# A change to a kernel

A Trainium2 kernel in raw Bass. Each change is traced through the code before it is run; then its result is given, and at the end why.

## The inputs

The reference program's inputs, by name, type and shape:

~~~text
dense_ctx: float32 [1024, 16]
ids: int32 [1024, 39]
tbl_0: float32 [125000, 16]
tbl_1: float32 [1000, 16]
tbl_2: float32 [1250, 16]
tbl_3: float32 [12500, 16]
tbl_4: float32 [1000, 16]
tbl_5: float32 [12500, 16]
tbl_6: float32 [125000, 16]
tbl_7: float32 [1000, 16]
tbl_8: float32 [125000, 16]
tbl_9: float32 [125000, 16]
tbl_10: float32 [12500, 16]
tbl_11: float32 [12500, 16]
tbl_12: float32 [1000, 16]
tbl_13: float32 [125000, 16]
tbl_14: float32 [1250, 16]
tbl_15: float32 [1250, 16]
tbl_16: float32 [12500, 16]
tbl_17: float32 [125000, 16]
tbl_18: float32 [125000, 16]
tbl_19: float32 [1250, 16]
tbl_20: float32 [1000, 16]
tbl_21: float32 [12500, 16]
tbl_22: float32 [125000, 16]
tbl_23: float32 [1250, 16]
tbl_24: float32 [12500, 16]
tbl_25: float32 [125000, 16]
tbl_26: float32 [12500, 16]
tbl_27: float32 [1000, 16]
tbl_28: float32 [1000, 16]
tbl_29: float32 [125000, 16]
tbl_30: float32 [1250, 16]
tbl_31: float32 [12500, 16]
tbl_32: float32 [125000, 16]
tbl_33: float32 [1250, 16]
tbl_34: float32 [1250, 16]
tbl_35: float32 [12500, 16]
tbl_36: float32 [1250, 16]
tbl_37: float32 [1250, 16]
tbl_38: float32 [125000, 16]
W_top1: float32 [272, 512]
b_top1: float32 [512]
W_top2: float32 [512, 256]
b_top2: float32 [256]
W_top3: float32 [256, 1]
L0_rec_W0: float32 [1521, 128]
L0_rec_W1: float32 [2496, 128]
L0_rec_W2: float32 [2496, 128]
L0_rec_b0: float32 [128]
L0_rec_b1: float32 [128]
L0_rec_b2: float32 [128]
~~~

## The kernel

This version passes the check below. Lines that stand in the diff are not repeated here, as marked.

~~~python
from contextlib import ExitStack
import concourse.bass as bass
from concourse import mybir
F32 = mybir.dt.float32
I32 = mybir.dt.int32
U32 = mybir.dt.uint32
ALU = mybir.AluOpType
ACT = mybir.ActivationFunctionType
AX = mybir.AxisListType
P = 128
B, F, D, L = 1024, 39, 16, 128
H = L // 2
NB = B // P
HD = D // 2
N = HD * P
BK = 512
NBK = N // BK
NST = 2 * NB
K = 3
SH = (F + 1) // 2
T0 = -(-SH // K)
# ... lines 22 to 40 stand in the diff
    w0_rows = nc.dram_tensor("w0_rows", [XR, F, L], F32, kind="Internal").ap()
    with ExitStack() as ctx:
        def sb(name, shape, dt=F32):
# ... lines 44 to 136 stand in the diff
            sp.dma_start(w0_cols[:, 0:F, :], w0v).then_inc(w0_copied, 16)
# ... lines 138 to 143 stand in the diff
                sp.dma_start(bias1[0:H, :], b1v[H:L, :]).then_inc(small_loaded, 16)
                sp.dma_start(bias1[H:L, :], b1v[0:H, :]).then_inc(small_loaded, 16)
                sp.dma_start(bias2[:, :], b2.rearrange("(l o) -> l o", o=1)).then_inc(small_loaded, 16)
# ... lines 147 to 323 stand in the diff
                    act.wait_ge(top_done, g + 1)
                    relu(hid1[:, m, n * BK:(n + 1) * BK], ps[g // 2][:, (g % 2) * BK:(g % 2 + 1) * BK],
                         bt1[:, m:m + 1], top_read)
                    g += 1
            for n in range(NBK):
                for m in range(M2 // P):
                    act.wait_ge(top_done, g + 1)
                    relu(hid2[:, m, n * BK:(n + 1) * BK], ps[(g % 8) // 2][:, (g % 2) * BK:(g % 2 + 1) * BK],
                         bt2[:, m:m + 1], top_read)
                    g += 1
            for n in range(NBK):
                act.wait_ge(top_done, g + 1)
                nc.scalar.activation(y[:, n * BK:(n + 1) * BK], ps[(g % 8) // 2][0:1, (g % 2) * BK:(g % 2 + 1) * BK],
                                     ACT.Copy).then_inc(top_read, 1)
# ... lines 338 to 406 stand in the diff
                        mm = nc.tensor.matmul(bank(g), w[:, m * P:(m + 1) * P], v[:, n * BK:(n + 1) * BK],
                                              start=(q == 0), stop=(q == len(parts) - 1))
                    mm.then_inc(top_done, 1)
                    g += 1
            for n in range(NBK):
                pe.wait_ge(top_read, (n + 1) * (M1 // P))
                for m in range(M2 // P):
                    if g - 8 >= (n + 1) * (M1 // P):
                        pe.wait_ge(top_read, g - 7)
                    for q in range(M1 // P):
                        mm = nc.tensor.matmul(bank(g), wt2[:, q, m * P:(m + 1) * P], hid1[:, q, n * BK:(n + 1) * BK],
                                              start=(q == 0), stop=(q == M1 // P - 1))
                    mm.then_inc(top_done, 1)
                    g += 1
            for n in range(NBK):
                pe.wait_ge(top_read, NBK * M1 // P + (n + 1) * (M2 // P))
                for q in range(M2 // P):
                    mm = nc.tensor.matmul(bank(g)[0:1, :], wt3[:, q:q + 1], hid2[:, q, n * BK:(n + 1) * BK],
                                          start=(q == 0), stop=(q == M2 // P - 1))
                mm.then_inc(top_done, 1)
                g += 1
_TBL = [f"tbl_{f}" for f in range(F)]
_INS = (["dense_ctx", "ids"] + _TBL + ["W_top1", "b_top1", "W_top2", "b_top2", "W_top3"]
        + ["L0_rec_W0", "L0_rec_W1", "L0_rec_W2", "L0_rec_b0", "L0_rec_b1", "L0_rec_b2"])
def kernel(**inputs):
    import numpy as _np
    import concourse.bacc as _bacc
    from concourse import mybir as _mybir
    from concourse.bass_utils import run_bass_kernel_spmd as _run
    nc = _bacc.Bacc("TRN2", target_bir_lowering=False, num_devices=1)
    arrays, aps = {}, {}
    for name in _INS:
        a = _np.ascontiguousarray(inputs[name])
        arrays[f"in_{name}_dram"] = a
        aps[name] = nc.dram_tensor(f"in_{name}_dram", a.shape, _mybir.dt.from_np(a.dtype), kind="ExternalInput").ap()
    out = nc.dram_tensor("out_0_dram", (B, 1), F32, kind="ExternalOutput").ap()
    args = [aps["dense_ctx"], aps["ids"], [aps[n] for n in _TBL]] + [aps[n] for n in _INS[2 + F:]]
    cin_tower(nc, *args, out)
    r = _run(nc, [arrays], core_ids=[0])
    return r.results[0]["out_0_dram"]
~~~

## The check

Each version is built for the chip and then run in the instruction-level simulator with its race detector on. The run must end, and the outputs must be finite and agree with the reference within bounds. A version can fail by a data race, a semaphore race, a deadlock, NaN or inf, wrong values, a read of memory that it has not written, or a refusal by the build. The simulator fills memory that was never written with NaN and refuses most reads of bytes that still belong to an earlier tile. The race detector takes semaphore waits and drains, with what follows from them, as order. Queue order serves between TensorE's matmuls and transposes, except in the row-tile case below; on another engine it does not order a compute instruction's write after an earlier compute instruction's read, whatever the distance. It also counts as data races, when nothing orders them, two engines on one PSUM bank and 32-partition quadrant, reads included; two matmuls from different row tiles of one tiling mode into one bank and quadrant; and two Pool instructions in which different Q7 cores both read or both write the same 16 partitions, the cores being counted from each operand's start partition. A wait on an engine's compute instruction covers its earlier compute instructions. Most reads of SBUF or PSUM bytes last written under another tensor's name are refused, padding included.

## Change 1, to the kernel above

~~~diff
--- before.py
+++ after.py
@@ -22,19 +22,59 @@
 R0 = K * F
 XR = F + T0 * K - 1
 T1 = -(-F // 2)
-RING = 5
 DN = 16
 M1, M2 = 512, 256
-HEAD = T0 + T1
+F32R = mybir.dt.float32r
+KINDS0 = "FDFFDFF"
+KINDS1 = "".join("G" if t % 2 == 0 else "D" if t % 6 == 3 else "F" for t in range(T1))
+KINDS = {0: KINDS0, 1: KINDS1, 2: KINDS1}
 ROUND = T0 + 2 * T1
 PAIR = 2 * ROUND
+HEAD = T0 + T1
+ROUND_KINDS = KINDS[0] + KINDS[2] + KINDS[1]
+HEAD_KINDS = KINDS[0] + KINDS[1]
+PAIR_KINDS = ROUND_KINDS + ROUND_KINDS
+LAST_KINDS = ROUND_KINDS + KINDS[2]
+RING = 4
+SPLIT_RING = 3
+XS_RING = 3
+LAG_SUB = 2
+LAG_READ = 3
+def kind(kinds, i):
+    return kinds[i] if i >= 0 else HEAD_KINDS[i + HEAD]
+def splits(kinds, i, which="DG"):
+    if i >= 0:
+        return sum(k in which for k in kinds[:i + 1])
+    return -sum(k in which for k in HEAD_KINDS[i + 1 + HEAD:])
+def total(which, j):
+    return sum(k in which for k in HEAD_KINDS) + j * sum(k in which for k in PAIR_KINDS)
 def slot(i):
     return i % RING if i >= 0 else (PAIR + i) % RING
+def split_slot(kinds, i):
+    n = splits(kinds, i) - 1
+    return n % SPLIT_RING if n >= 0 else (splits(PAIR_KINDS, PAIR - 1) + n) % SPLIT_RING
 def before(i):
     m = i - 1
     while slot(m) != slot(i):
         m -= 1
     return m
+def split_before(kinds, i):
+    m = i - 1
+    while m >= -HEAD and (kind(kinds, m) == "F" or split_slot(kinds, m) != split_slot(kinds, i)):
+        m -= 1
+    return m if m >= -HEAD else None
+def start(j):
+    return HEAD + PAIR * j
+def rows1(t):
+    return P if 2 * t + 1 < F else H
+def which_tile(kinds, i):
+    if i < 0:
+        i += HEAD
+        return (0, i) if i < T0 else (1, i - T0)
+    if kinds is LAST_KINDS and i >= ROUND:
+        return 2, i - ROUND
+    i %= ROUND
+    return (0, i) if i < T0 else (2, i - T0) if i < T0 + T1 else (1, i - T0 - T1)
 def cin_tower(nc, dense, ids, tables, w_top1, b_top1, w_top2, b_top2, w_top3, w0, w1, w2, b0, b1, b2, out):
     xT = nc.dram_tensor("xT", [NB, 2, XR, N], F32, kind="Internal").ap()
     w0_cols = nc.dram_tensor("w0_cols", [F, XR, L], F32, kind="Internal").ap()
@@ -44,93 +84,144 @@
             return ctx.enter_context(nc.sbuf_tensor(name, shape, dt))
         def sem(name):
             return ctx.enter_context(nc.semaphore(name))
-        ps = [ctx.enter_context(nc.psum_tensor(n, [P, N], F32)) for n in ("cur0", "cur1", "cur2", "spare")]
-        cur0, cur1, cur2, spare = ps
+        curA, curB, h1, h2 = [ctx.enter_context(nc.psum_tensor(n, [P, N], F32)) for n in ("curA", "curB", "h1", "h2")]
         ident = sb("ident", [P, P])
         idx = sb("idx", [P, F], I32)
         emb = sb("emb", [P, F * D])
-        xc = sb("xc", [F, 2, N])
+        dn = sb("dn", [P, NB, DN])
+        xc = sb("xc", [F, N])
         xk = sb("xk", [R0, N])
-        xs = sb("xs", [R0, T0, N])
+        xs = sb("xs", [R0, XS_RING, N])
         xr = sb("xr", [P, T1, N])
         z = sb("z", [P, RING, N])
-        h1 = sb("h1", [P, N])
-        h2 = sb("h2", [P, N])
+        zh = sb("zh", [P, SPLIT_RING, N], F32R)
+        zl = sb("zl", [P, SPLIT_RING, N], F32R)
         direct = sb("direct", [P, N])
         last = sb("last", [P, N])
-        w0s = sb("w0s", [P, T0, L])
-        w1s = sb("w1s", [P, T1, L])
-        w2s = sb("w2s", [P, T1, L])
+        zA = sb("zA", [P, B])
+        zB = sb("zB", [P, B])
+        sumA = sb("sumA", [P, P])
+        sumB = sb("sumB", [P, P])
         bias0 = sb("bias0", [P, 1])
         bias1 = sb("bias1", [P, 1])
         bias2 = sb("bias2", [P, 1])
-        zA = sb("zA", [P, B])
-        zB = sb("zB", [P, B])
-        zC = sb("zC", [DN, B])
-        sumA = sb("sumA", [P, P])
-        sumB = sb("sumB", [P, P])
-        w0t = z[:, 0, 0:T0 * L].rearrange("p (t l) -> p t l", t=T0)
-        dn = z[:, 1, 0:NB * DN].rearrange("p (j c) -> p j c", j=NB)
+        bt1 = sb("bt1", [P, M1 // P])
+        bt2 = sb("bt2", [P, M2 // P])
+        wt3 = sb("wt3", [P, M2 // P])
+        wf = {n: sb(f"wf{n}", [P, KINDS[n].count("F"), L]) for n in KINDS}
+        wh = {n: sb(f"wh{n}", [P, len(KINDS[n]) - KINDS[n].count("F"), L], F32R) for n in KINDS}
+        wl = {n: sb(f"wl{n}", [P, len(KINDS[n]) - KINDS[n].count("F"), L], F32R) for n in KINDS}
+        def full_at(n, t):
+            return KINDS[n][:t].count("F")
+        def split_at(n, t):
+            return t - full_at(n, t)
+        per = N // L
+        stage = {0: xr[:, 0:1, :].rearrange("p a (t l) -> p (a t) l", l=L)[:, 0:T0, :],
+                 1: xr[:, 2:2 + -(-T1 // per), :].rearrange("p a (t l) -> p (a t) l", l=L)[:, 0:T1, :],
+                 2: xr[:, 5:5 + -(-T1 // per), :].rearrange("p a (t l) -> p (a t) l", l=L)[:, 0:T1, :]}
+        w0t = xr[:, 1:2, :].rearrange("p a (t l) -> p (a t) l", l=L)[:, 0:T0, :]
+        emb1 = zB[:, 0:F * D]
         hid1 = xr[:, 0:M1 // P, :]
         hid2 = xr[:, 4:4 + M2 // P, :]
         y = xr[0:1, 6, :]
-        wA = sb("wA", [P, M1])
-        wB = sb("wB", [P, M1])
-        wC = sb("wC", [DN, M1])
-        wt2 = sb("wt2", [P, M1 // P, M2])
-        wt3 = sb("wt3", [P, M2 // P])
-        bt1 = sb("bt1", [P, M1 // P])
-        bt2 = sb("bt2", [P, M2 // P])
+        wA = xr[:, 7, 0:M1]
+        wB = xr[:, 7, M1:2 * M1]
+        wC = xr[0:DN, 8, 0:M1]
+        wt2 = xr[:, 9, :].rearrange("p (k n) -> p k n", n=M2)
+        zC = xr[0:DN, 10, :]
+        TOP_SLOTS = 11
         ident_zeroed = sem("ident_zeroed")
         ident_ready = sem("ident_ready")
         idx_loaded = sem("idx_loaded")
         gathered = sem("gathered")
+        emb_copied = sem("emb_copied")
         small_loaded = sem("small_loaded")
         weights_loaded = sem("weights_loaded")
         w0_copied = sem("w0_copied")
         w0_zeroed = sem("w0_zeroed")
         w0_loaded = sem("w0_loaded")
-        w0_ready = sem("w0_ready")
+        w0_summed = sem("w0_summed")
+        w_hi = sem("w_hi")
+        w_lo = sem("w_lo")
         transposed = sem("transposed")
         xc_copied = sem("xc_copied")
-        xT_written = sem("xT_written")
-        xs_loaded = sem("xs_loaded")
+        xT_written = [sem(f"xT_written{h}") for h in range(2)]
+        xk_loaded = sem("xk_loaded")
+        xs_loaded = [sem(f"xs_loaded{r}") for r in range(XS_RING)]
         xr_loaded = [sem(f"xr_loaded{q}") for q in range(T1 // 2)]
         z_ready = sem("z_ready")
+        hi_ready = sem("hi_ready")
+        lo_dve = sem("lo_dve")
+        lo_pool = sem("lo_pool")
         z_used = sem("z_used")
-        evac0 = sem("evac0")
-        evac1 = sem("evac1")
-        evac2 = sem("evac2")
+        read0 = sem("read0")
+        read1 = sem("read1")
+        read2 = sem("read2")
         sum_done = sem("sum_done")
         add_done = sem("add_done")
+        top_loaded = sem("top_loaded")
         dense_turned = sem("dense_turned")
         dense_copied = sem("dense_copied")
         top_done = sem("top_done")
         top_read = sem("top_read")
         out_written = sem("out_written")
         block = ctx.enter_context(nc.Block())
-        def first_tile(j):
-            return HEAD + PAIR * j
         @block.gpsimd
         def _(pool):
+            def load_ids(b):
+                pool.dma_start(idx[:, :], ids[bass.ds(b * P, P), :]).then_inc(idx_loaded, 16)
+            def gather(f, to):
+                nc.gpsimd.indirect_dma_start(
+                    out=to[:, f * D:(f + 1) * D], out_offset=None, in_=tables[f],
+                    in_offset=bass.IndirectOffsetOnAxis(ap=idx[:, f:f + 1].bitcast(U32), axis=0),
+                ).then_inc(gathered, 16)
+            def subtract(kinds, j, i):
+                if kind(kinds, i) == "G":
+                    r = rows1(which_tile(kinds, i)[1])
+                    q = split_slot(kinds, i)
+                    pool.wait_ge(hi_ready, total("DG", j) + splits(kinds, i))
+                    nc.gpsimd.tensor_tensor(zl[0:r, q, :], z[0:r, slot(i), :], zh[0:r, q, :],
+                                            ALU.subtract).then_inc(lo_pool, 1)
+            load_ids(0)
             nc.gpsimd.memset(ident[:], 1.0).then_inc(ident_zeroed, 1)
+            pool.wait_ge(idx_loaded, 16)
+            for f in range(F):
+                gather(f, emb)
             pool.wait_ge(ident_zeroed, 1)
             nc.gpsimd.affine_select(out=ident[:], in_=ident[:], compare_op=ALU.is_equal, fill=0.0, base=0,
                                     pattern=[[-1, P]], channel_multiplier=1).then_inc(ident_ready, 1)
-            def gather(j):
-                pool.dma_start(idx[:, :], ids[bass.ds(j * P, P), :]).then_inc(idx_loaded, 16)
-                pool.wait_ge(idx_loaded, 16 * (j + 1))
-                pool.nop(nofuse=True)
-                for f in range(F):
-                    nc.gpsimd.indirect_dma_start(
-                        out=emb[:, f * D:(f + 1) * D], out_offset=None, in_=tables[f],
-                        in_offset=bass.IndirectOffsetOnAxis(ap=idx[:, f:f + 1].bitcast(U32), axis=0),
-                    ).then_inc(gathered, 16)
-            gather(0)
-            with pool.Fori(1, NB) as j:
-                pool.wait_ge(gathered, 16 * F * j)
-                pool.wait_ge(transposed, 4 * j)
-                gather(j)
+            pool.wait_ge(gathered, 16 * F)
+            load_ids(1)
+            pool.wait_ge(idx_loaded, 32)
+            f = 0
+            while f < F - T1:
+                gather(f, emb1)
+                f += 1
+            for i in range(-HEAD, 0):
+                if i >= -T1:
+                    gather(f, emb1)
+                    f += 1
+                subtract(PAIR_KINDS, 0, i)
+            def turn(kinds, j, gathers):
+                f = 0
+                first, step = 22, (PAIR - 26) / F
+                for i in range(len(kinds)):
+                    subtract(kinds, j, i)
+                    if gathers and i == first:
+                        pool.wait_ge(gathered, 16 * F * (j + 2))
+                        pool.wait_ge(transposed, 4 * (j + 2))
+                        load_ids(j + 2)
+                    if gathers and i == first + 1:
+                        pool.wait_ge(idx_loaded, 16 * (j + 3))
+                        pool.nop(nofuse=True)
+                    while gathers and f < F and i >= first + 1 + f * step:
+                        gather(f, emb)
+                        f += 1
+                assert not gathers or f == F
+            with pool.Fori(0, NB - 2) as j:
+                turn(PAIR_KINDS, j, True)
+            turn(PAIR_KINDS, NB - 2, False)
+            turn(LAST_KINDS, NB - 1, False)
         @block.sync
         def _(sp):
             w0v = w0.rearrange("(f g) l -> f g l", f=F)
@@ -138,6 +229,13 @@
             sp.dma_start(w0_cols[:, F:XR, :], w0v[:, 0:XR - F, :]).then_inc(w0_copied, 16)
             sp.dma_start(w0_rows[0:F, :, :], w0v).then_inc(w0_copied, 16)
             sp.dma_start(w0_rows[F:XR, :, :], w0v[0:XR - F, :, :]).then_inc(w0_copied, 16)
+            full = P * (T1 - 1)
+            for w, n, cols in ((w1, 1, ((0, H, H), (H, 0, H))), (w2, 2, ((0, 0, L),))):
+                for to, fr, m in cols:
+                    sp.dma_start(stage[n][:, 0:T1 - 1, to:to + m],
+                                 w[0:full, fr:fr + m].rearrange("(t p) l -> p t l", p=P)).then_inc(weights_loaded, 16)
+                    sp.dma_start(stage[n][0:H, T1 - 1, to:to + m],
+                                 w[full:full + H, fr:fr + m]).then_inc(weights_loaded, 16)
             with nc.allow_non_contiguous_dma(reason="a few small columns"):
                 sp.dma_start(bias0[:, :], b0.rearrange("(l o) -> l o", o=1)).then_inc(small_loaded, 16)
                 b1v = b1.rearrange("(l o) -> l o", o=1)
@@ -147,177 +245,243 @@
                 sp.dma_start(bt1[:, :], b_top1.rearrange("(m p) -> p m", p=P)).then_inc(small_loaded, 16)
                 sp.dma_start(bt2[:, :], b_top2.rearrange("(m p) -> p m", p=P)).then_inc(small_loaded, 16)
                 sp.dma_start(wt3[:, :], w_top3.rearrange("(m p) o -> p (m o)", p=P)).then_inc(small_loaded, 16)
-                sp.dma_start(dn, dense.rearrange("(j p) c -> p j c", p=P)).then_inc(small_loaded, 16)
+                sp.dma_start(dn[:, :, :], dense.rearrange("(j p) c -> p j c", p=P)).then_inc(small_loaded, 16)
             sp.wait_ge(w0_copied, 64)
-            sp.wait_ge(w0_zeroed, 2)
+            sp.wait_ge(w0_zeroed, 1)
             for t in range(T0):
                 for k in range(K):
                     s = K * t + k
                     if s < SH:
                         cols = bass.AP(w0_cols.tensor, s * L, [[(XR + 1) * L, F], [1, L]])
-                        sp.dma_start(w0s[k:R0:K, t, :], cols).then_inc(w0_loaded, 16)
+                        sp.dma_start(stage[0][k:R0:K, t, :], cols).then_inc(w0_loaded, 16)
                     if 0 < s < SH:
                         rows = bass.AP(w0_rows.tensor, s * F * L, [[(F + 1) * L, F], [1, L]])
                         sp.dma_start(w0t[k:R0:K, t, :], rows).then_inc(w0_loaded, 16)
-            full = P * (T1 - 1)
-            for w, ws, cols in ((w1, w1s, ((0, H, H), (H, 0, H))), (w2, w2s, ((0, 0, L),))):
-                for to, fr, n in cols:
-                    sp.dma_start(ws[:, 0:T1 - 1, to:to + n],
-                                 w[0:full, fr:fr + n].rearrange("(t p) l -> p t l", p=P)).then_inc(weights_loaded, 16)
-                    sp.dma_start(ws[0:H, T1 - 1, to:to + n],
-                                 w[full:full + H, fr:fr + n]).then_inc(weights_loaded, 16)
-            def load_xs(j, half):
+            def load_xk(b, half):
                 for k in range(K):
-                    src = bass.AP(xT.tensor, (2 * j + half) * XR * N + k * N, [[N, F], [K * N, T0], [1, N]])
-                    sp.dma_start(xs[k:R0:K, :, :], src).then_inc(xs_loaded, 16)
-                    src = bass.AP(xT.tensor, (2 * j + half) * XR * N, [[N, F], [1, N]])
-                    sp.dma_start(xk[k:R0:K, :], src).then_inc(xs_loaded, 16)
-            def load_xr(q, j, half):
+                    src = bass.AP(xT.tensor, (2 * b + half) * XR * N, [[N, F], [1, N]])
+                    sp.dma_start(xk[k:R0:K, :], src).then_inc(xk_loaded, 16)
+            def load_xs(t, b, half):
+                for k in range(K):
+                    src = bass.AP(xT.tensor, ((2 * b + half) * XR + K * t + k) * N, [[N, F], [1, N]])
+                    sp.dma_start(xs[k:R0:K, t % XS_RING, :], src).then_inc(xs_loaded[t % XS_RING], 16)
+            def load_xr(q, b, half):
                 for par in range(2):
                     n = 2 if 4 * q + 2 + par < F else 1
-                    src = bass.AP(xT.tensor, (2 * j + half) * XR * N + (4 * q + par) * N,
-                                  [[0, H], [2 * N, n], [1, N]])
+                    src = bass.AP(xT.tensor, ((2 * b + half) * XR + 4 * q + par) * N, [[0, H], [2 * N, n], [1, N]])
                     sp.dma_start(xr[par * H:par * H + H, 2 * q:2 * q + n, :], src).then_inc(xr_loaded[q], 16)
-            def round_loads(s, base, j_next, half_next):
-                sp.wait_ge(xT_written, 32 * (j_next + 1))
-                sp.wait_ge(z_ready, base - T1)
-                load_xs(j_next, half_next)
+            def first_xs(b, half):
+                load_xk(b, half)
+                for t in range(XS_RING):
+                    load_xs(t, b, half)
+            def round_loads(s, j, i, b, half, b2, half2):
+                for t in range(XS_RING, T0):
+                    sp.wait_ge(z_ready, start(j) + i + t - XS_RING + 1)
+                    load_xs(t, b, half)
                 for q in range(T1 // 2):
-                    sp.wait_ge(z_ready, base + T0 + 2 * q + 2)
-                    load_xr(q, j_next, half_next)
-            sp.wait_ge(xT_written, 32)
-            load_xs(0, 0)
-            for q in range(T1 // 2):
+                    sp.wait_ge(z_ready, start(j) + i + T0 + 2 * q + 2)
+                    load_xr(q, b, half)
+                if b2 is not None:
+                    sp.wait_ge(xT_written[half2], 32 * (b2 + 1))
+                    first_xs(b2, half2)
+            sp.wait_ge(xT_written[0], 32)
+            first_xs(0, 0)
+            sp.wait_ge(w_lo, sum(len(k) - k.count("F") for k in KINDS.values()))
+            sp.wait_ge(w_hi, sum(len(k) for k in KINDS.values()))
+            for t in range(XS_RING, T0):
+                sp.wait_ge(z_ready, t - XS_RING + 1)
+                load_xs(t, 0, 0)
+                load_xr(t - XS_RING, 0, 0)
+            for q in range(T0 - XS_RING, T1 // 2):
                 load_xr(q, 0, 0)
-            sp.dma_start(wA[0:H, :], w_top1[H:2 * H, :]).then_inc(small_loaded, 16)
-            sp.dma_start(wA[H:P, :], w_top1[0:H, :]).then_inc(small_loaded, 16)
-            sp.dma_start(wB[:, :], w_top1[P:2 * P, :]).then_inc(small_loaded, 16)
-            sp.dma_start(wC[:, :], w_top1[2 * P:2 * P + DN, :]).then_inc(small_loaded, 16)
-            sp.dma_start(wt2[:, :, :], w_top2.rearrange("(k p) n -> p k n", p=P)).then_inc(small_loaded, 16)
+            sp.wait_ge(z_ready, T0)
+            sp.wait_ge(xT_written[1], 32)
+            first_xs(0, 1)
             with sp.Fori(0, NB - 1) as j:
-                round_loads(2 * j, first_tile(j), j, 1)
-                round_loads(2 * j + 1, first_tile(j) + ROUND, j + 1, 0)
-            round_loads(NST - 2, first_tile(NB - 1), NB - 1, 1)
+                round_loads(2 * j, j, 0, j, 1, j + 1, 0)
+                round_loads(2 * j + 1, j, ROUND, j + 1, 0, j + 1, 1)
+            round_loads(NST - 2, NB - 1, 0, NB - 1, 1, None, None)
+            sp.wait_ge(z_ready, start(NB - 1) + ROUND + TOP_SLOTS)
+            sp.dma_start(wA[0:H, :], w_top1[H:2 * H, :]).then_inc(top_loaded, 16)
+            sp.dma_start(wA[H:P, :], w_top1[0:H, :]).then_inc(top_loaded, 16)
+            sp.dma_start(wB[:, :], w_top1[P:2 * P, :]).then_inc(top_loaded, 16)
+            sp.dma_start(wC[:, :], w_top1[2 * P:2 * P + DN, :]).then_inc(top_loaded, 16)
+            sp.dma_start(wt2[:, :, :], w_top2.rearrange("(k p) n -> p k n", p=P)).then_inc(top_loaded, 16)
             sp.wait_ge(top_read, 14)
             sp.dma_start(out.rearrange("b o -> o b"), y).then_inc(out_written, 16)
             sp.wait_ge(out_written, 16)
         @block.vector
         def _(dve):
-            nc.vector.memset(w0s[:], 0.0).then_inc(w0_zeroed, 1)
-            nc.vector.memset(w0t, 0.0).then_inc(w0_zeroed, 1)
+            nc.vector.memset(xr[:, 0:2, :], 0.0).then_inc(w0_zeroed, 1)
+            def weight_lo(n, t, m):
+                dve.wait_ge(w_hi, m + 1)
+                dst, q = wl[n], split_at(n, t)
+                nc.vector.tensor_tensor(dst[:, q, :], stage[n][:, t, :], wh[n][:, q, :], ALU.subtract).then_inc(w_lo, 1)
             dve.wait_ge(w0_loaded, 16 * (2 * SH - 1))
-            nc.vector.tensor_tensor(w0s[:], w0s[:], w0t, ALU.add).then_inc(w0_ready, 1)
-            def product(base, i, a, b, rows):
-                dve.wait_ge(z_used, base + before(i) + 1)
-                nc.vector.tensor_tensor(z[0:rows, slot(i), :], a, b, ALU.mult).then_inc(z_ready, 1)
-            def layer0(base, i, s, half):
-                dve.wait_ge(xs_loaded, 32 * K * (s + 1))
-                for t in range(T0):
-                    product(base, i + t, xk[:, :], xs[:, t, :], R0)
-            def layer12(base, i, s, h):
-                for t in range(T1):
-                    if t % 2 == 0:
+            nc.vector.tensor_tensor(stage[0], stage[0], w0t, ALU.add).then_inc(w0_summed, 1)
+            m = 0
+            for n in (1, 2, 0):
+                for t in range(len(KINDS[n])):
+                    if KINDS[n][t] != "F":
+                        weight_lo(n, t, m)
+                    m += 1
+            def product(kinds, j, i, s):
+                n, t = which_tile(kinds, i)
+                m = before(i)
+                if m >= -HEAD and kind(kinds, m) == "G":
+                    dve.wait_ge(lo_pool, total("G", j) + splits(kinds, m, "G"))
+                if m >= -HEAD and kind(kinds, m) == "F":
+                    dve.wait_ge(z_used, start(j) + m + 1)
+                if n == 0:
+                    if t == 0:
+                        dve.wait_ge(xk_loaded, 16 * K * (s + 1))
+                    r, loads = t % XS_RING, len(range(t % XS_RING, T0, XS_RING))
+                    dve.wait_ge(xs_loaded[r], 16 * K * (loads * s + t // XS_RING + 1))
+                    nc.vector.tensor_tensor(z[0:R0, slot(i), :], xk[:, :], xs[:, r, :], ALU.mult).then_inc(z_ready, 1)
+                else:
+                    if t == 0 and n == 1:
+                        dve.wait_ge(read0, 3 * (s + 1))
+                    if t == 0 and n == 2:
+                        dve.wait_ge(read1, 3 * (s + 1))
+                    if t % 2 == 0 and n == 1:
                         dve.wait_ge(xr_loaded[t // 2], 32 * (s + 1))
-                    rows = P if 2 * t + 1 < F else H
-                    product(base, i + t, xr[0:rows, t, :], h[0:rows, :], rows)
-            def sum_d(src, s, half, j, which, total, part):
-                dst = total[:, bass.ds(j * P, P)]
+                    r, h = rows1(t), h1 if n == 1 else h2
+                    nc.vector.tensor_tensor(z[0:r, slot(i), :], xr[0:r, t, :], h[0:r, :], ALU.mult).then_inc(z_ready, 1)
+            def subtract(kinds, j, i):
+                if i >= -HEAD and kind(kinds, i) == "D":
+                    n, t = which_tile(kinds, i)
+                    r = R0 if n == 0 else rows1(t)
+                    q = split_slot(kinds, i)
+                    dve.wait_ge(hi_ready, total("DG", j) + splits(kinds, i))
+                    nc.vector.tensor_tensor(zl[0:r, q, :], z[0:r, slot(i), :], zh[0:r, q, :],
+                                            ALU.subtract).then_inc(lo_dve, 1)
+            def sum_d(src, s, half, b, which, total_, part):
+                dst = total_[:, bass.ds(b * P, P)]
                 nc.vector.tensor_reduce(part[:] if half else dst, src[:].rearrange("p (d b) -> p b d", d=HD),
                                         AX.X, ALU.add).then_inc(sum_done, 1)
                 if half:
                     dve.wait_ge(sum_done, 2 * s + 1 + which)
                     nc.vector.tensor_tensor(dst, dst, part[:], ALU.add).then_inc(add_done, 1)
-            def round_(s, base, i, j, half):
-                layer0(base, i, s + 1, 1 - half)
-                dve.wait_ge(evac1, 3 * (s + 1))
-                sum_d(direct, s, half, j, 0, zA, sumA)
-                layer12(base, i + T0, s, h2)
-                dve.wait_ge(evac0, 3 * (s + 2))
-                for t in range(T1):
-                    if t == 8:
-                        dve.wait_ge(evac2, s + 1)
-                        sum_d(last, s, half, j, 1, zB, sumB)
-                    if t % 2 == 0:
-                        dve.wait_ge(xr_loaded[t // 2], 32 * (s + 2))
-                    rows = P if 2 * t + 1 < F else H
-                    product(base, i + T0 + T1 + t, xr[0:rows, t, :], h1[0:rows, :], rows)
-            dve.wait_ge(dense_turned, 1)
-            dve.wait_ge(w0_ready, 1)
-            dve.wait_ge(xs_loaded, 32 * K)
-            for t in range(HEAD):
-                if t == T0:
-                    dve.wait_ge(evac0, 3)
-                if t >= RING:
-                    dve.wait_ge(z_used, HEAD + before(t - HEAD) + 1)
-                if t < T0:
-                    nc.vector.tensor_tensor(z[0:R0, slot(t - HEAD), :], xk[:, :], xs[:, t, :],
-                                            ALU.mult).then_inc(z_ready, 1)
-                else:
-                    u = t - T0
-                    if u % 2 == 0:
-                        dve.wait_ge(xr_loaded[u // 2], 32)
-                    rows = P if 2 * u + 1 < F else H
-                    nc.vector.tensor_tensor(z[0:rows, slot(t - HEAD), :], xr[0:rows, u, :], h1[0:rows, :],
-                                            ALU.mult).then_inc(z_ready, 1)
+            def round_(kinds, s, j, i0, b, half):
+                for u in range(ROUND):
+                    i = i0 + u
+                    if u == T0:
+                        dve.wait_ge(read1, 3 * (s + 1))
+                        sum_d(direct, s, half, b, 0, zA, sumA)
+                    if u == T0 + T1 + 8:
+                        dve.wait_ge(read2, s + 1)
+                        sum_d(last, s, half, b, 1, zB, sumB)
+                    product(kinds, j, i, s if T0 <= u < T0 + T1 else s + 1)
+                    subtract(kinds, j, i - LAG_SUB)
+            for i in range(-HEAD, 0):
+                product(PAIR_KINDS, 0, i, 0)
+                subtract(PAIR_KINDS, 0, i - LAG_SUB)
             with dve.Fori(0, NB - 1) as j:
-                round_(2 * j, first_tile(j), 0, j, 0)
-                round_(2 * j + 1, first_tile(j), ROUND, j, 1)
-            base = first_tile(NB - 1)
-            round_(NST - 2, base, 0, NB - 1, 0)
-            dve.wait_ge(evac1, 3 * NST)
+                round_(PAIR_KINDS, 2 * j, j, 0, j, 0)
+                round_(PAIR_KINDS, 2 * j + 1, j, ROUND, j, 1)
+            round_(LAST_KINDS, NST - 2, NB - 1, 0, NB - 1, 0)
+            for i in range(ROUND, ROUND + T1 + LAG_SUB):
+                if i < ROUND + T1:
+                    product(LAST_KINDS, NB - 1, i, NST - 1)
+                subtract(LAST_KINDS, NB - 1, i - LAG_SUB)
+            dve.wait_ge(read1, 3 * NST)
             sum_d(direct, NST - 1, 1, NB - 1, 0, zA, sumA)
-            layer12(base, ROUND, NST - 1, h2)
-            dve.wait_ge(evac2, NST)
+            dve.wait_ge(read2, NST)
             sum_d(last, NST - 1, 1, NB - 1, 1, zB, sumB)
         @block.scalar
         def _(act):
-            def copy_xc(j):
-                if j is not 0:
-                    act.wait_ge(xT_written, 32 * j)
-                for r in range(4):
-                    act.wait_ge(transposed, 4 * j + r + 1)
-                    nc.scalar.activation(xc[:, r // 2, (r % 2) * BK:(r % 2 + 1) * BK],
-                                         spare[0:F, (r % 2) * BK:(r % 2 + 1) * BK], ACT.Copy).then_inc(xc_copied, 1)
-                act.wait_ge(xc_copied, 4 * (j + 1))
-                to = [xT[bass.ds(j, 1), :, 0:F, :], xT[bass.ds(j, 1), :, F:XR, :]]
-                act.dma_start(to[0].rearrange("o h f c -> (o f) h c"), xc[:, :, :]).then_inc(xT_written, 16)
-                act.dma_start(to[1].rearrange("o h f c -> (o f) h c"),
-                              xc[0:XR - F, :, :]).then_inc(xT_written, 16)
+            def weight_hi(n, t):
+                if KINDS[n][t] == "F":
+                    dst = wf[n][:, full_at(n, t), :]
+                else:
+                    dst = wh[n][:, split_at(n, t), :]
+                r = P if n == 0 else rows1(t)
+                nc.scalar.activation(dst[0:r, :], stage[n][0:r, t, :], ACT.Copy).then_inc(w_hi, 1)
+            act.wait_ge(weights_loaded, 16 * 6)
+            for n in (1, 2, 0):
+                if n == 0:
+                    act.wait_ge(w0_summed, 1)
+                for t in range(len(KINDS[n])):
+                    weight_hi(n, t)
+            def hi(kinds, j, i):
+                if kind(kinds, i) != "F":
+                    n, t = which_tile(kinds, i)
+                    r = R0 if n == 0 else rows1(t)
+                    act.wait_ge(z_ready, start(j) + i + 1)
+                    m = split_before(kinds, i)
+                    if m is not None:
+                        act.wait_ge(z_used, start(j) + m + 1)
+                    nc.scalar.activation(zh[0:r, split_slot(kinds, i), :], z[0:r, slot(i), :],
+                                         ACT.Copy).then_inc(hi_ready, 1)
+            def copy_xc(b, half, cur):
+                if half == 1:
+                    act.wait_ge(xT_written[0], 32 * (b + 1))
+                elif b is not 0:
+                    act.wait_ge(xT_written[1], 32 * b)
+                for r in range(2):
+                    act.wait_ge(transposed, 4 * b + 2 * half + r + 1)
+                    nc.scalar.activation(xc[:, r * BK:(r + 1) * BK], cur[0:F, r * BK:(r + 1) * BK],
+                                         ACT.Copy).then_inc(xc_copied, 1)
+                act.wait_ge(xc_copied, 4 * b + 2 * half + 2)
+                to = xT[bass.ds(b, 1), half, :, :].rearrange("o f c -> (o f) c")
+                act.dma_start(to[0:F, :], xc[:, :]).then_inc(xT_written[half], 16)
+                act.dma_start(to[F:XR, :], xc[0:XR - F, :]).then_inc(xT_written[half], 16)
             def relu(dst, src, bias, done):
                 nc.scalar.activation(dst, src, ACT.Relu, bias=bias).then_inc(done, 1)
-            def read0(s, base_done):
-                act.wait_ge(z_used, base_done)
-                relu(h1[0:H, :], cur0[0:H, :], bias0[0:H, :], evac0)
-                relu(h1[H:P, :], cur0[0:H, :], bias0[0:H, :], evac0)
+            def take0(s, cur):
+                relu(h1[0:H, :], cur[0:H, :], bias0[0:H, :], read0)
+                relu(h1[H:P, :], cur[0:H, :], bias0[0:H, :], read0)
                 if s is not 0:
                     act.wait_ge(sum_done, 2 * s - 1)
-                relu(direct[H:P, :], cur0[H:P, :], bias0[H:P, :], evac0)
-            def read1(base_done):
-                act.wait_ge(z_used, base_done)
-                relu(h2[0:H, :], cur1[H:P, :], bias1[H:P, :], evac1)
-                relu(h2[H:P, :], cur1[H:P, :], bias1[H:P, :], evac1)
-                relu(direct[0:H, :], cur1[0:H, :], bias1[0:H, :], evac1)
-            def read2(base_done):
-                act.wait_ge(z_used, base_done)
-                relu(last[:, :], cur2[:, :], bias2[:, :], evac2)
-            act.wait_ge(dense_turned, 1)
-            nc.scalar.activation(zC[:, :], spare[0:DN, :], ACT.Copy).then_inc(dense_copied, 1)
-            copy_xc(0)
+                relu(direct[H:P, :], cur[H:P, :], bias0[H:P, :], read0)
+            def take1(cur):
+                relu(h2[0:H, :], cur[H:P, :], bias1[H:P, :], read1)
+                relu(h2[H:P, :], cur[H:P, :], bias1[H:P, :], read1)
+                relu(direct[0:H, :], cur[0:H, :], bias1[0:H, :], read1)
+            def take2(cur):
+                relu(last[:, :], cur[:, :], bias2[:, :], read2)
+            copy_xc(0, 0, curA)
+            copy_xc(0, 1, curB)
             act.wait_ge(small_loaded, 16 * 8)
-            read0(0, T0)
-            read1(HEAD)
-            def round_(s, base, copy_next):
-                read0(s + 1, base + T0)
-                if copy_next is not None:
-                    copy_xc(copy_next)
-                read2(base + T0 + T1)
-                read1(base + ROUND)
+            for i in range(-HEAD, 0):
+                hi(PAIR_KINDS, 0, i)
+                if i == -T1 - 1 + LAG_READ:
+                    act.wait_ge(z_used, T0)
+                    take0(0, curA)
+            act.wait_ge(gathered, 2 * 16 * F)
+            act.wait_ge(transposed, 4)
+            nc.scalar.activation(emb[:, :], emb1, ACT.Copy).then_inc(emb_copied, 1)
+            def round_(kinds, s, j, i0, cur, other, b_next):
+                for u in range(ROUND):
+                    i = i0 + u
+                    hi(kinds, j, i)
+                    if u == LAG_READ - 1:
+                        act.wait_ge(z_used, start(j) + i0)
+                        take1(other)
+                    if u == T0 - 1 + LAG_READ:
+                        act.wait_ge(z_used, start(j) + i0 + T0)
+                        take0(s + 1, cur)
+                    if b_next is not None and u in (T0 + 7, T0 + 13):
+                        copy_xc(b_next, int(u == T0 + 13), cur)
+                    if u == T0 + T1 - 1 + LAG_READ:
+                        act.wait_ge(z_used, start(j) + i0 + T0 + T1)
+                        take2(other)
             with act.Fori(0, NB - 1) as j:
-                round_(2 * j, first_tile(j), j + 1)
-                round_(2 * j + 1, first_tile(j) + ROUND, None)
-            round_(NST - 2, first_tile(NB - 1), None)
-            read2(first_tile(NB - 1) + ROUND + T1)
-            act.wait_ge(small_loaded, 16 * 13)
+                round_(PAIR_KINDS, 2 * j, j, 0, curA, curB, j + 1)
+                round_(PAIR_KINDS, 2 * j + 1, j, ROUND, curB, curA, None)
+            j = NB - 1
+            round_(LAST_KINDS, NST - 2, j, 0, curA, curB, None)
+            for i in range(ROUND, ROUND + T1):
+                hi(LAST_KINDS, j, i)
+                if i == ROUND - 1 + LAG_READ:
+                    act.wait_ge(z_used, start(j) + ROUND)
+                    take1(curA)
+                if i == ROUND + 16:
+                    act.wait_ge(dense_turned, 1)
+                    nc.scalar.activation(zC, h1[0:DN, :], ACT.Copy).then_inc(dense_copied, 1)
+            act.wait_ge(z_used, start(j) + ROUND + T1)
+            take2(curB)
+            ps = (h1, curA, h2, curB)
             g = 0
             for n in range(NBK):
                 for m in range(M1 // P):
@@ -338,69 +502,93 @@
                 g += 1
         @block.tensor
         def _(pe):
-            def transposes(j):
-                pe.wait_ge(gathered, 16 * F * (j + 1))
-                pe.nop(nofuse=True)
+            def transposes(half, cur):
                 ev = emb[:, :].rearrange("p (f d) -> p f d", d=D)
-                for r in range(4):
-                    if r >= 2:
-                        pe.wait_ge(xc_copied, 4 * j + r - 1)
+                for r in range(2):
+                    for c in range(4):
+                        mm = nc.tensor.transpose(cur[0:F, r * BK + c * P:r * BK + (c + 1) * P],
+                                                 ev[:, :, HD * half + 4 * r + c], ident[:, :])
+                    mm.then_inc(transposed, 1)
+            def contract(kinds, j, i, cur, tiles):
+                n, t = which_tile(kinds, i)
+                r = R0 if n == 0 else rows1(t)
+                first, stop = t == 0, t == tiles - 1
+                def passes(w, v, start_, stop_):
+                    for b in range(NBK):
+                        mm = nc.tensor.matmul(cur[:, b * BK:(b + 1) * BK], w[0:r, :], v[0:r, b * BK:(b + 1) * BK],
+                                              start=start_, stop=stop_)
+                    return mm
+                if kind(kinds, i) == "F":
+                    pe.wait_ge(z_ready, start(j) + i + 1)
+                    mm = passes(wf[n][:, full_at(n, t), :], z[:, slot(i), :], first, stop)
+                else:
+                    q, w = split_slot(kinds, i), split_at(n, t)
+                    pe.wait_ge(hi_ready, total("DG", j) + splits(kinds, i))
+                    passes(wl[n][:, w, :], zh[:, q, :], first, False)
+                    passes(wh[n][:, w, :], zh[:, q, :], False, False)
+                    lo = lo_dve if kind(kinds, i) == "D" else lo_pool
+                    pe.wait_ge(lo, total(kind(kinds, i), j) + splits(kinds, i, kind(kinds, i)))
+                    mm = passes(wh[n][:, w, :], zl[:, q, :], False, stop)
+                mm.then_inc(z_used, 1)
+            pe.wait_ge(ident_ready, 1)
+            pe.wait_ge(gathered, 16 * F)
+            transposes(0, curA)
+            transposes(1, curB)
+            pe.wait_ge(w_hi, sum(len(k) for k in KINDS.values()))
+            pe.wait_ge(w_lo, sum(len(k) - k.count("F") for k in KINDS.values()))
+            pe.wait_ge(xc_copied, 4)
+            for i in range(-HEAD, 0):
+                if i < -T1:
+                    contract(PAIR_KINDS, 0, i, curA, T0)
+                else:
+                    contract(PAIR_KINDS, 0, i, curB, T1)
+            def round_(kinds, s, j, i0, cur, other, b_next):
+                if s is not 0:
+                    pe.wait_ge(read2, s)
+                for u in range(T0):
+                    contract(kinds, j, i0 + u, cur, T0)
+                pe.wait_ge(read1, 3 * (s + 1))
+                for u in range(T0, T0 + T1):
+                    contract(kinds, j, i0 + u, other, T1)
+                    if b_next is not None and u == T0 + 4:
+                        pe.wait_ge(read0, 3 * (s + 2))
+                        pe.wait_ge(emb_copied, 1)
+                        pe.wait_ge(gathered, 16 * F * (b_next + 1))
                         pe.nop(nofuse=True)
-                    for c in range(4):
-                        d = 4 * r + c
-                        src = ev[:, :, d]
-                        mm = nc.tensor.transpose(spare[0:F, (r % 2) * BK + c * P:(r % 2) * BK + (c + 1) * P],
-                                                 src, ident[:, :])
-                    mm.then_inc(transposed, 1)
-            def contract(cur, w, base, i, tiles, rows_of):
-                for t in range(tiles):
-                    pe.wait_ge(z_ready, base + i + t + 1)
-                    r = rows_of(t)
-                    for b in range(NBK):
-                        mm = nc.tensor.matmul(cur[:, b * BK:(b + 1) * BK], w[0:r, t, :],
-                                              z[0:r, slot(i + t), b * BK:(b + 1) * BK],
-                                              start=(t == 0), stop=(t == tiles - 1))
-                    mm.then_inc(z_used, 1)
-            def rows0(t):
-                return R0
-            def rows12(t):
-                return P if 2 * t + 1 < F else H
-            pe.wait_ge(ident_ready, 1)
-            pe.wait_ge(small_loaded, 16 * 8)
-            for c in range(NB):
-                mm = nc.tensor.transpose(spare[0:DN, c * P:(c + 1) * P], dn[:, c, :], ident[:, :])
-            mm.then_inc(dense_turned, 1)
-            pe.wait_ge(dense_copied, 1)
-            transposes(0)
-            pe.wait_ge(w0_ready, 1)
-            contract(cur0, w0s, HEAD, -HEAD, T0, rows0)
-            pe.wait_ge(weights_loaded, 16 * 6)
-            contract(cur1, w1s, HEAD, -T1, T1, rows12)
-            def round_(s, base, i, copy_next):
-                pe.wait_ge(evac0, 3 * (s + 1))
-                contract(cur0, w0s, base, i, T0, rows0)
-                if copy_next is not None:
-                    transposes(copy_next)
-                if s is not 0:
-                    pe.wait_ge(evac2, s)
-                contract(cur2, w2s, base, i + T0, T1, rows12)
-                pe.wait_ge(evac1, 3 * (s + 1))
-                contract(cur1, w1s, base, i + T0 + T1, T1, rows12)
+                        transposes(0, cur)
+                    if b_next is not None and u == T0 + 10:
+                        pe.wait_ge(xc_copied, 4 * b_next + 2)
+                        pe.nop(nofuse=True)
+                        transposes(1, cur)
+                pe.wait_ge(read0, 3 * (s + 2))
+                if b_next is not None:
+                    pe.wait_ge(xc_copied, 4 * b_next + 4)
+                for u in range(T0 + T1, ROUND):
+                    contract(kinds, j, i0 + u, cur, T1)
             with pe.Fori(0, NB - 1) as j:
-                round_(2 * j, first_tile(j), 0, j + 1)
-                round_(2 * j + 1, first_tile(j), ROUND, None)
-            round_(NST - 2, first_tile(NB - 1), 0, None)
-            pe.wait_ge(evac2, NST - 1)
-            contract(cur2, w2s, first_tile(NB - 1), ROUND, T1, rows12)
-            pe.wait_ge(small_loaded, 16 * 13)
-            pe.wait_ge(evac0, 3 * NST)
-            pe.wait_ge(evac1, 3 * NST)
-            pe.wait_ge(evac2, NST)
-            pe.wait_ge(add_done, 2 * NB)
-            g = 0
+                round_(PAIR_KINDS, 2 * j, j, 0, curA, curB, j + 1)
+                round_(PAIR_KINDS, 2 * j + 1, j, ROUND, curB, curA, None)
+            j = NB - 1
+            round_(LAST_KINDS, NST - 2, j, 0, curA, curB, None)
+            pe.wait_ge(read2, NST - 1)
+            for i in range(ROUND, ROUND + T1):
+                contract(LAST_KINDS, j, i, curB, T1)
+                if i == ROUND + 13:
+                    for c in range(NB):
+                        mm = nc.tensor.transpose(h1[0:DN, c * P:(c + 1) * P], dn[:, c, :], ident[:, :])
+                    mm.then_inc(dense_turned, 1)
+            ps = (h1, curA, h2, curB)
             def bank(g):
                 return ps[(g % 8) // 2][:, (g % 2) * BK:(g % 2 + 1) * BK]
+            pe.wait_ge(top_loaded, 16 * 5)
+            pe.wait_ge(dense_copied, 1)
+            pe.wait_ge(read1, 3 * NST)
+            pe.wait_ge(add_done, 2 * NB - 2)
+            g = 0
             for n in range(NBK):
+                if n == 1:
+                    pe.wait_ge(read2, NST)
+                    pe.wait_ge(add_done, 2 * NB)
                 for m in range(M1 // P):
                     parts = ((wA, zA), (wB, zB), (wC, zC))
                     for q, (w, v) in enumerate(parts):
~~~

### Trace

1. Hunks in order.
- Constants: RING 5→4, new kinds F/D/G, SPLIT_RING 3, XS_RING 3, LAG_SUB 2, and index helpers.
- Tensors: PSUM curA, curB, h1, h2. SBUF zh, zl, wh, wl in float32r and wf in fp32. Weight staging and the top weights wA, wB, wC and wt2 become views of xr, and emb1 a view of zB.
- Semaphores: w_hi, w_lo, hi_ready, lo_dve, lo_pool, read0..2, per-slot xs_loaded and others.
- Pool: gathers spread out, plus a subtract for G tiles.
- SP: staging loads, xs in a ring of 3, top weights wA, wB, wC and wt2 late.
- DVE: weight low parts, `product`, and a subtract for D tiles.
- ACT: weight high parts, `hi`, xc per half, PSUM relus.
- PE: three passes for split tiles, transposes into curA/curB, dense transposes late into h1.

2. Constants by hand. F=39, SH=20, T0=7, R0=117, XR=59, T1=20, ROUND=47, PAIR=94, HEAD=27. KINDS0 has D at t=1 and 4. KINDS1 has G at the ten even t, D at 3, 9, 15, and F at the other seven. Each of KINDS1 and KINDS2 has 13 split tiles.

3. Space, in bytes per partition:
- ident 512, idx 156, emb 2496, dn 512: 3676.
- xc, xk 8192; xs 12288; xr 81920; z 16384; zh and zl 24576: 143360.
- direct, last, zA, zB 16384; sums 1024; small columns 44: 17452.
- wf 19·512=9728; wh and wl 2·28·512=28672: 38400.

The total is 202888, under the roughly 212992 usable. PSUM is four tensors of 4096 bytes, 16 KiB exactly. Both fit.

4. Are the staged weights written before they are read? stage[0] is xr slot 0, w0t slot 1, stage[1] slots 2–4, stage[2] slots 5–7. `memset(xr[:, 0:2, :], 0.0)` covers the first two, and the w0 loads wait on it. Tile 19 of w1 and w2 has only 64 rows loaded. It is kind F, so `weight_lo` skips it, and `weight_hi` reads `0:r` with r=64. weights_loaded gets 2·2+1·2=6 DMAs, matching `16 * 6`. load_xr overwrites the staging only after SP's w_lo wait of 28 and w_hi wait of 47, which are the numbers of increments. Closed.

5. Gathers: block 0 goes to emb, and Pool waits `16 * F` before loading new ids, so block 1's increments cannot satisfy PE's first wait. emb1 is copied to emb after `gathered` 2·16·39 and `transposed` 4. Closed.

6. Ring arithmetic. slot(-27)=67%4=3, slot(-26)=0, slot(-25)=1, slot(-24)=2, slot(-23)=3, slot(-22)=0. Across the pair boundary, before(0)=-2 (92%4=0), before(1)=-1, before(2)=-4, before(3)=-3. The same mapping serves 90..93 of the preceding pair, so slots stay consistent. Product 0 waits on the low part of -2 (t=18, G), and product 1 on z_used of -1 (t=19, F). The last D before them, -5 (t=15), has its subtract issued after product -3. That subtract therefore does not keep PE from -1, and adds no cycle there.

7. zh and zl reuse. `hi` waits `z_used` for split_before, the PE's last use of that split slot. Both subtracts wait for hi_ready of their own tile before writing zl, so the PE read of the old zl is covered through ACT's wait. Closed.

8. PE passes. For a split first tile (layer 1, t=0, G), `passes(wl..., first, False)` starts both banks, and the two later passes accumulate. Low parts are waited on by kind: `lo_dve` for D, `lo_pool` for G. Pool's operands z, zh, zl are all in SBUF, so the rule that GpSimd cannot reach PSUM is kept.

9. Reuse of z, by the kind of the slot's previous tile m. `product` waits as follows:
- G: `dve.wait_ge(lo_pool, ...)`. Pool has read z, and its own wait on hi_ready covers ACT's read.
- F: `dve.wait_ge(z_used, start(j) + m + 1)`. PE has read z.
- D: neither `if` matches, so there is no wait for the slot.

With D the readers of z slot m are ACT's `hi` and DVE's own subtract. ACT's read is covered by the subtract's `dve.wait_ge(hi_ready, ...)`. What orders the DVE subtract's read before the DVE product's write?

10. First trip with D: m=-26 (layer 0, t=1), slot 0. DVE's order with LAG_SUB=2 is:
- product(-24), t=3, then subtract(-26), which reads `z[0:117, 0, :]` and increments lo_dve.
- product(-23), t=4, where before is -27, kind F, so z_used ≥ 1.
- subtract(-25): kind F, nothing issued.
- product(-22), t=5, where before is -26, kind D. It writes `z[0:R0, 0, :]`.

Both touch partitions 0–116 of the same 4096 bytes. DVE never waits on lo_dve; its only waiter is PE.

11. Does an indirect path cover the read?
- The z_used ≥ 1 wait in product(-23) comes from contract(-27), which waited only for z_ready ≥ 1, an instruction before subtract(-26).
- product(-22) waits `xs_loaded[2]` for its second load. SP issues load_xs(5) after `z_ready` ≥ 5-3+1=3, i.e. product(-25). That too precedes subtract(-26), which follows the fourth product.
- xk_loaded is waited only at t=0.

No wait after subtract(-26) implies its completion. The check states that queue order on an engine other than TensorE does not order a compute instruction's write after an earlier compute instruction's read, at any distance. The Trainium skill's VectorE page describes a pipeline gap between ops but warns that it is not a data-visibility fence; it states no write-after-read guarantee for overlapping instructions that would override the check. This pair is unordered.

12. Middle and last trips. In the steady loop m=1 reads slot 1 after product 3, and product 5 writes it. Product 4 waits for z_used of 0, again earlier than the subtract. For D at t=3 of a layer-1 run, product t=7 has no slot wait either, and product t=6 waits only on lo_pool of t=2. In the last run, t=15 followed by t=19 has the same shape. The pattern repeats throughout, independent of timing.

13. Remaining places. Stage sums: direct is rewritten after `sum_done` 2s-1, and sumA is reused a full pair later, behind many z_used waits. PSUM h1 is read by DVE in layer products and rewritten by take0 after z_used of later tiles, which depend on those products. The top MLP's xr slots 7–9 are loaded after z_ready of start+ROUND+11, past those slots' products. Nothing here fails before step 10. Whether the builder accepts every float32r operand is not settled by the printed lines, but ACT and the subtracts write zh, zl, wh, wl in that dtype.

14. Weighing. The missing wait in the D case is met early in the head, at the sixth product, on every schedule. In-order execution would likely keep the values right, so it would appear as a data race on z rather than as wrong numbers. A build refusal over float32r is the smaller alternative. The forecast is a data race between DVE's subtract reading z and DVE's product rewriting that slot.

Verdict before the run: it fails with a data race (chance of passing: 8 in 100).

### Result

The version failed with a data race.

~~~text
RaceCondition: Single-core race (core 0)
WRITE(z) without proper synchronization with prior op READ(z) which is DVE instruction #35, but this WRITE is only synchronized with DVE instructions through #33.
Prior Instruction I-1600 : DVE TensorTensor wait:S[hi_ready]>=1 out=[dt.float32r@zl_set+2048:[[3072, 117], [1, 1024]]] in=[dt.float32@z_set:[[4096, 117], [1, 1024]], dt.float32r@zh_set+2048:[[3072, 117], [1, 1024]]] op=AluOpType.subtract  update:S[lo_dve]++1
Current Instruction I-1605 : DVE TensorTensor wait:S[xs_loaded2]>=96 out=[dt.float32@z_set:[[4096, 117], [1, 1024]]] in=[dt.float32@xk_set:[[1024, 117], [1, 1024]], dt.float32@xs_set+2048:[[3072, 117], [1, 1024]]] op=AluOpType.mult  update:S[z_ready]++1
~~~

## Trying a fix

Steps 9 to 11 found it: I-1600 is `subtract(-26)` reading z slot 0, and I-1605 is product(-22) rewriting it, ordered only through DVE #33, not #35. The D case needs a `lo_dve` wait. Two late ACT reads that would deadlock are moved too.

~~~diff
--- before.py
+++ after.py
@@ -331,4 +331,6 @@
                 if m >= -HEAD and kind(kinds, m) == "G":
                     dve.wait_ge(lo_pool, total("G", j) + splits(kinds, m, "G"))
+                if m >= -HEAD and kind(kinds, m) == "D":
+                    dve.wait_ge(lo_dve, total("D", j) + splits(kinds, m, "D"))
                 if m >= -HEAD and kind(kinds, m) == "F":
                     dve.wait_ge(z_used, start(j) + m + 1)
@@ -446,5 +448,5 @@
             for i in range(-HEAD, 0):
                 hi(PAIR_KINDS, 0, i)
-                if i == -T1 - 1 + LAG_READ:
+                if i == -T1 - 1:
                     act.wait_ge(z_used, T0)
                     take0(0, curA)
@@ -472,9 +474,8 @@
             j = NB - 1
             round_(LAST_KINDS, NST - 2, j, 0, curA, curB, None)
+            act.wait_ge(z_used, start(j) + ROUND)
+            take1(curA)
             for i in range(ROUND, ROUND + T1):
                 hi(LAST_KINDS, j, i)
-                if i == ROUND - 1 + LAG_READ:
-                    act.wait_ge(z_used, start(j) + ROUND)
-                    take1(curA)
                 if i == ROUND + 16:
                     act.wait_ge(dense_turned, 1)
~~~

The D subtract precedes its slot's next product, so its wait can be met. Hidden behind the race, `hi(-20)` awaits product(-20), which awaits `read0` from a `take0` placed after hi(-18). The last run has this cycle with `read1` and `take1(curA)`. Both reads now precede the dependent tiles, after `z_used` counts that PE can reach. A race in the loops or the top layers remains the main risk. Chance of passing: 80 in 100.

The patched version passed the check.

The patched version passed, so the race on z is cured; it was not run on a chip. The run does not test alone the two hunks that move `take0(0, curA)` and `take1(curA)`, and neither deadlock was seen in a run. A product now waits for the completion of a D subtract on its own engine. `LAG_READ` is given up at those two reads, and the split scheme stays.

## Why change 1 failed

The check's rule decides: on an engine other than TensorE, queue order does not order a compute instruction's write after an earlier compute instruction's read. The old kernel waited `z_used` of `before(i)` for every product whose slot had held an earlier tile. DVE read z there only once, as `w0t` in the weight sum, and waited `w0_ready` before the first product.

The rule behind the two moved reads is that an engine waits forever if the increment it awaits depends on an instruction that stands later in its own stream.

On a chip the VectorE queue is strict FIFO by the Trainium skill's PSUM page, and another product stands between the two, so likely only the checker objects. The skill's stale-data measurement concerns reads after writes. Not run.

The trace in hindsight. The forecast before the first run was right, by the right cause. Steps 9 to 11 decided it: the missing D branch, then the search for an indirect path.

Step 12 is false in "product t=6 waits only on lo_pool of t=2": in a layer-1 run t=6 is even, so it also waits `xr_loaded[t // 2]`. That load does not cover the subtract either.

Step 13 missed a cycle. `hi` of tile -20 (t=0, kind G) waits z_ready 8. That is the eighth product, after the reported sixth, so the race hid it. The last run has a second cycle, which step 13 also missed: `hi` of tile ROUND waits for a product that waits `read1` 3·NST, and ACT reaches `take1(curA)` only at i=ROUND+2. Both cycles follow from the code; no run showed them, because the patched version moves both reads along with the added wait.

The float32r doubt of step 13 is settled: the program was built, and the patched version passed.

To carry over. When a change replaces one uniform slot-reuse wait by a wait per kind of previous tile, list every kind and every reader of the slot, the writing engine's own earlier reads included, and find the wait, or other order that the check accepts, that covers each.
